# A change to a kernel

A Trainium2 kernel in raw Bass. Each change is traced through the code before it is run; then its result is given, and at the end why.

## The inputs

From the reference program:

~~~python
kernel_name = 'mk_xattn_ffn_d1_seqx_r2_4c7ecb'
~~~

The reference program's inputs, by name, type and shape:

~~~text
x: float32 [16, 512, 512]
ctx_1024: float32 [16, 77, 512]
L0_xattn_w_sim: float32 [1536]
L0_xattn_b_sim: float32 [1]
L0_xattn_W_qv: float32 [2048, 512]
L0_xattn_b_qv: float32 [512]
L0_ffn_W1: float32 [512, 2048]
L0_ffn_b1: float32 [2048]
L0_ffn_quantum_phases: float32 [2048]
L0_ffn_quantum_weights_real: float32 [2048]
L0_ffn_quantum_weights_imag: float32 [2048]
L0_ffn_W2: float32 [2048, 512]
L0_ffn_b2: float32 [512]
~~~

## The kernel

This version passes the check below. Parts that the changes do not touch are left out, as marked.

~~~python
from contextlib import ExitStack
import numpy as np
import concourse.bass as bass
from concourse import mybir
ALU = mybir.AluOpType
ACT = mybir.ActivationFunctionType
AX = mybir.AxisListType
F32 = mybir.dt.float32
F32R = mybir.dt.float32r
P = 128
TWO_PI = 2 * np.pi
TURN = 1 / TWO_PI
TWO_PI_BELOW = float(np.nextafter(np.float32(TWO_PI), np.float32(0)))
PI_BELOW = float(np.nextafter(np.float32(np.pi), np.float32(0)))
ROUND = 1.5 * 2.0 ** 23
TP1 = 6.28125
TP2 = float(np.float32(np.round((TWO_PI - TP1) * 2 ** 20) / 2 ** 20))
TP3 = float(np.float32(TWO_PI - TP1 - TP2))
EPS = 1e-5
def xattn_ffn(nc, x, ctx_rows, w_sim, b_sim, W_qv, b_qv, W1, b1, theta, w_real, w_imag, W2, b2, out):
    B, R, D = x.shape
    J = ctx_rows.shape[1]
    F = W1.shape[1]
    C = D // P
    RT = R // P
    FT = F // P
    CR = 112
    CN = B * J // CR
    NV = 4 * FT + 2 * C
    LAG = 3
    NA = 10
    HSCALE = float(0.1 * TURN)
    assert R == 512 and D == 512 and CN * CR == B * J and FT % 4 == 0 and B % 2 == 0
    x_rows = x.rearrange("b (t p) d -> b p t d", p=P)
    out_rows = out.rearrange("b (t p) d -> b p t d", p=P)
    ctx_flat = ctx_rows.rearrange("b j d -> (b j) d")
    w1_dram = W1.rearrange("(c p) f -> p c f", p=P)
    w2_dram = W2.rearrange("(f p) d -> f p d", p=P)
    wqv_dram = W_qv.rearrange("(q c p) d -> q p c d", q=4, p=P)
    w2_split = nc.dram_tensor("w2_split", [FT, P, 2 * D], F32).ap()
    wq_split = nc.dram_tensor("wq_split", [C, P, 2 * D], F32).ap()
    hq_split = nc.dram_tensor("hq_split", [B * J, 2 * D], F32).ap()
    hqw_split = nc.dram_tensor("hqw_split", [B * J, 2 * D], F32).ap()
    g_split = nc.dram_tensor("g_split", [P, 2 * C, B * J], F32).ap()
    v_dram = nc.dram_tensor("v_dram", [B * J, 1], F32).ap()
    with ExitStack() as ctx:
# ... lines 47 to 50 left out
        def sem(name):
            return ctx.enter_context(nc.semaphore(name))
        acc = psum("acc", [P, RT, D])
        hid = psum("hid", [P, 2, R])
        mis = psum("mis", [P, 2, 512])
        w1_sb = sb("w1_sb", [P, C, F])
# ... lines 57 to 62 left out
        X = sb("X", [P, 2, RT, D])
        xin = sb("xin", [P, 2, D])
# ... lines 65 to 69 left out
        w0s = sb("w0s", [P, 2, 2, D], F32R)
# ... lines 71 to 84 left out
        cols = sb("cols", [P, NV])
        phase, wre, wim, b1c = (cols[:, k * FT:(k + 1) * FT] for k in range(4))
        w1c, w3c = (cols[:, 4 * FT + k * C:4 * FT + (k + 1) * C] for k in range(2))
        kth = sb("kth", [P, FT])
        arg = sb("arg", [P, 2, FT])
        trig = sb("trig", [P, 2, FT])
        hbias = sb("hbias", [P, FT])
        camp = sb("camp", [P, FT])
        bsim = sb("bsim", [P, 1])
        vraw = sb("vraw", [P, 2])
        st = sb("st", [P, RT, 6])
        mv = sb("mv", [P, RT, 3])
# ... lines 97 to 102 left out
        eps_t = sb("eps_t", [P, RT])
        rstd = sb("rstd", [P, RT])
        rmax = sb("rmax", [P, RT])
        rsum = sb("rsum", [P, RT])
        rrec = sb("rrec", [P, RT])
        gmax = sb("gmax", [P, 1])
        esum = sb("esum", [P, 1])
        erec = sb("erec", [P, 1])
        hb_raw = sb("hb_raw", [P, C])
        hb = sb("hb", [P, C])
        s_const = sem("s_const"); s_w1 = sem("s_w1"); s_w03 = sem("s_w03"); s_ident0 = sem("s_ident0")
        s_ident = sem("s_ident"); s_chain = sem("s_chain"); s_args = sem("s_args"); s_trig = sem("s_trig")
        s_consts = sem("s_consts"); s_mhalf = sem("s_mhalf"); s_cols = sem("s_cols"); s_w1q_raw = sem("s_w1q_raw")
        s_w1q_hi = sem("s_w1q_hi"); s_w1q_lo = sem("s_w1q_lo")
        c_raw = [sem(f"c_raw{i}") for i in range(2)]; c_hqhi = sem("c_hqhi"); c_hqlo = sem("c_hqlo"); c_vr = sem("c_vr"); c_v = sem("c_v")
        c_stored = [sem(f"c_stored{i}") for i in range(2)]; c_tr = sem("c_tr"); c_thi = sem("c_thi"); c_tlo = sem("c_tlo")
        c_g = sem("c_g"); c_ghi = sem("c_ghi"); c_glo = sem("c_glo"); c_mm = sem("c_mm")
        c_whi = sem("c_whi"); c_wlo = sem("c_wlo")
        r_raw = [sem(f"r_raw{i}") for i in range(2)]; r_hi = sem("r_hi"); r_lo = sem("r_lo")
        r_stored = [sem(f"r_stored{i}") for i in range(2)]
        w1_hi = sem("w1_hi"); w1_lo = sem("w1_lo"); w2_in = [sem(f"w2_in{i}") for i in range(4)]
        hid_done = sem("hid_done"); t_done = sem("t_done"); h2_done = sem("h2_done"); k_done = sem("k_done")
        r_done = sem("r_done"); s_done = sem("s_done"); q_done = sem("q_done")
        act_hi = sem("act_hi"); act_lo = sem("act_lo"); ffn2_done = sem("ffn2_done")
        a_evac = sem("a_evac"); b_evac = sem("b_evac"); out_stored = sem("out_stored")
        ctx_in = sem("ctx_in"); xin_in = [sem(f"xin_in{i}") for i in range(2)]; x_in = sem("x_in")
        wq_in = [sem(f"wq_in{i}") for i in range(2)]
        st1 = sem("st1"); mo1 = sem("mo1"); rs1 = sem("rs1"); xn1 = sem("xn1"); tr1 = sem("tr1")
        t1_hi = sem("t1_hi"); t1_lo = sem("t1_lo"); sim_done = sem("sim_done"); simt_done = sem("simt_done")
        simr_done = sem("simr_done"); rmax_done = sem("rmax_done"); shift_done = sem("shift_done")
        exp_done = sem("exp_done"); rsum_done = sem("rsum_done"); rrec_done = sem("rrec_done")
        prob_done = sem("prob_done"); mbc_done = sem("mbc_done"); gmax_done = sem("gmax_done")
        ebc_done = sem("ebc_done"); erec_done = sem("erec_done"); at_done = sem("at_done")
        at_hi = sem("at_hi"); at_lo = sem("at_lo"); hqh_done = sem("hqh_done"); full_done = sem("full_done")
        hbr_done = sem("hbr_done"); hb_done = sem("hb_done")
        w0t_done = sem("w0t_done"); w0_hi = sem("w0_hi"); w0_lo = sem("w0_lo")
        prt_done = sem("prt_done"); pr_hi = sem("pr_hi"); pr_lo = sem("pr_lo")
        chunk_done = sem("chunk_done"); att_done = sem("att_done")
        xb_done = sem("xb_done"); x2_done = sem("x2_done"); xb2_done = sem("xb2_done")
        st2 = sem("st2"); mo2 = sem("mo2"); rs2 = sem("rs2"); xn2 = sem("xn2"); tr2 = sem("tr2")
        t2_hi = sem("t2_hi"); t2_lo = sem("t2_lo")
        def need(eng, s, count):
            if isinstance(count, int) and count <= 0:
                return
            eng.wait_ge(s, count)
# ... lines 148 to 157 left out
        def context_steps(eng, step):
            step(0, 0, 0, False)
            step(1, 0, 1, False)
            with eng.Fori(1, CN // 2 - 1) as i:
                step(2 * i, i, 0, False)
                step(2 * i + 1, i, 1, False)
            for s in range(CN - 3, CN):
                step(s, s // 2, s % 2, s == CN - 1)
        c_rows = [h2[0:CR, q] for q in range(2)]
        c_split = [prs[0:CR, q] for q in range(2)]
        c_turned = [act[:, 2 * q, :, 0:C * CR] for q in range(2)]
        c_gfull = [ph[:, q, 0:C * CR] for q in range(2)]
        c_gsplit = [act[:, 2 * q + 1, :, 0:C * CR] for q in range(2)]
# ... lines 171 to 177 stand in the diff
            col = lambda v: v.rearrange("(t p) -> t p", p=P)
            at = lambda k, n: tmp_w[k:k + n, 0:P]
            row = lambda v, n: v.rearrange("(a d) -> a d", a=1).to_broadcast([n, D])
            def xin_load(n, t):
                if t < 2:
                    need(sp, tr2, RT * n - 2 + t + 1)
                else:
# ... lines 185 to 192 stand in the diff
                      (at(4 * FT + C, C), col(w_sim[2 * D:3 * D])),
                      (bsim[:], b_sim.rearrange("(a d) -> a d", a=1).to_broadcast([P, 1])),
                      (e_bc[:], row(w_sim[D:2 * D], P)), (bqv_bc[:], row(b_qv, P)), (b2_bc[:], row(b2, P))]
            for dst, src in consts:
                sp.dma_start(dst, src).then_inc(s_const, 16)
            def rows_in(s, q):
                need(sp, c_hqlo, s - 1)
                need(sp, c_vr, s - 1)
# ... lines 201 to 207 stand in the diff
                sp.wait_ge(c_hqlo, s + 1)
                sp.dma_start(hq_split[rows, :], c_split[q].bitcast(F32).rearrange("p a d -> p (a d)")
                             ).then_inc(c_stored[q], 16)
                if ahead:
                    rows_in(s + 2, q)
                settle(sp)
                sp.wait_ge(c_v, s + 1)
                sp.dma_start(v_dram[rows, :], vsum[0:CR, q:q + 1]).then_inc(c_stored[q], 16)
                sp.wait_ge(c_glo, s + 1)
                for a in range(2):
# ... lines 218 to 232 stand in the diff
                sp.dma_start(gs[:].bitcast(F32), g_split[:, :, rows]).then_inc(ctx_in, 16)
                sp.dma_start(vj[0:J], v_dram[rows, :]).then_inc(ctx_in, 16)
                sp.dma_start(hqs[0:J].bitcast(F32).rearrange("p a d -> p (a d)"), hq_split[rows, :]
                             ).then_inc(ctx_in, 16)
                sp.dma_start(hqw[0:J].bitcast(F32).rearrange("p a d -> p (a d)"), hqw_split[rows, :]
                             ).then_inc(ctx_in, 16)
            def weight_in(k, q, src):
                need(sp, r_lo, k - 1)
                sp.dma_start(w_raw[q], src).then_inc(r_raw[q], 16)
            def weight_out(k, q, dst):
                sp.wait_ge(r_lo, k + 1)
                sp.dma_start(dst, w2s[:, q].bitcast(F32).rearrange("p a d -> p (a d)")).then_inc(r_stored[q], 16)
            for q in range(2):
# ... lines 246 to 253 stand in the diff
            def w2_load(b, f):
                g = FT * b + f
# ... lines 256 to 265 stand in the diff
                else:
                    sp.wait_ge(chunk_done, (C - 1) * n + c - 1)
                sp.dma_start(wqs[:, c % 2].bitcast(F32).rearrange("p a d -> p (a d)"), wq_split[c]
                             ).then_inc(wq_in[c % 2], 16)
            def store(b, par):
                sp.wait_ge(b_evac, RT * (b + 1))
                sp.dma_start(out_rows[bass.ds(b, 1)].rearrange("b p t d -> (b p) t d"), X[:, par]
# ... lines 273 to 295 stand in the diff
                wq_load(0, 2)
                wq_load(0, 3)
            def body(b, par, first, last):
                n, pn = b + 1, 1 - par
                for f in range(FT):
                    if f == 0 and not last:
                        xin_load(n, 0)
                        xin_load(n, 1)
                    w2_load(b, f)
                    if f == 0 and not last:
                        ctx_load(n)
                    if f == 3 and not first:
                        store(b - 1, pn)
                    if last:
                        continue
                    if f == 1:
                        xin_load(n, 2)
                        xin_load(n, 3)
                    if f == 5:
                        x_load(n, pn)
                    if f == NA - 2:
                        wq_load(n, 0)
                        wq_load(n, 1)
                    if f == NA:
                        wq_load(n, 2)
                        wq_load(n, 3)
            def rest():
                for t in range(RT):
                    sp.wait_ge(b_evac, RT * (B - 1) + t + 1)
                    sp.dma_start(out_rows[B - 1, :, t], X[:, (B - 1) % 2, t]).then_inc(out_stored, 16)
                sp.wait_ge(out_stored, 16 * (B - 1 + RT))
            batches(sp, attention_first, body, rest)
        @block.tensor
        def _(pe):
# ... lines 330 to 337 left out
            pe.transpose(hid[:, 0, 0:NV], tmp_w[0:NV, 0:P], ident[0:NV, 0:NV]).then_inc(s_cols, 1)
            def turn(s, i, q):
                pe.wait_ge(c_raw[q], 16 * i + 16)
                if not (isinstance(s, int) and s < 2):
                    pe.wait_ge(c_tlo, s - 1)
                    pe.wait_ge(c_g, C * (s - 1))
                for c in range(C):
                    tr = pe.transpose(mis[:, q, c * CR:(c + 1) * CR], c_rows[q][:, c * P:(c + 1) * P],
                                      ident[0:CR, 0:CR])
                tr.then_inc(c_tr, 1)
            def turn_and_multiply(s, i, q, last):
                if not last:
                    turn(s + 1, i + q, 1 - q)
                pe.wait_ge(c_tlo, s + 1)
                if not (isinstance(s, int) and s < 2):
                    pe.wait_ge(c_wlo, s - 1)
                for c in range(C):
                    hq = c_turned[q][:, :, c * CR:(c + 1) * CR]
                    w = w1q[:, :, c]
                    three(hid[0:CR, q], hq[:, 0], hq[:, 1], w[:, 0], w[:, 1], c == 0, c == C - 1,
                          c_mm if c == C - 1 else None)
            def hidden(b, f, par):
                g = FT * b + f
                pe.wait_ge(w1_lo, g + 1)
                need(pe, h2_done, g - 1)
# ... lines 363 to 365 left out
                for c in range(C):
                    three(hid[:, f % 2], w[:, 0, c], w[:, 1, c], T[:, par, 0, c], T[:, par, 1, c],
                          c == 0, c == C - 1, hid_done if c == C - 1 else None)
            def second(b, f, whole):
# ... lines 370 to 374 left out
                for t in range(RT):
                    if f == 0:
                        need(pe, b_evac, RT * (b - 1) + t + 1)
# ... lines 378 to 382 left out
            def transpose_rows(n, t, ready, done, left):
                pe.wait_ge(ready, RT * n + t + 1)
                need(pe, *left)
                for c in range(C):
                    tr = pe.transpose(mis[:, t % 2, c * P:(c + 1) * P], xin[:, t % 2, c * P:(c + 1) * P], ident[:])
                tr.then_inc(done, 1)
            def tr_first(n, t):
                transpose_rows(n, t, xn1, tr1, (t2_lo, RT * n - 2 + t + 1) if t < 2 else (t1_lo, RT * n + t - 1))
# ... lines 391 to 455 left out
            def attention_first():
                pe.wait_ge(c_g, C * CN)
# ... lines 458 to 465 left out
            def body(b, par, first, last):
                n, pn = b + 1, 1 - par
                for f in range(FT):
                    if f != NA + 1 or last:
                        hidden(b, f, par)
                    if f == 1 and not last:
                        tr_first(n, 0)
                        tr_first(n, 1)
                    if f == 6 and not last:
                        spread_max(n)
                    if f == NA - 1 and not last:
                        hq_hat(n, 0)
                    if f == NA and not last:
# ... lines 479 to 481 left out
                    if f == NA + 1 and not last:
                        continue
                    if f == NA + 2 and not last:
                        second(b, NA - LAG, False)
                        second(b, NA - LAG + 1, False)
                    if f >= LAG:
                        second(b, f - LAG, last)
                    elif not first:
                        second(b - 1, FT + f - LAG, False)
                    if last:
# ... lines 492 to 506 left out
                        tr_second(n, 3)
            def rest():
                for f in range(FT - LAG, FT):
                    second(B - 1, f, True)
            batches(pe, attention_first, body, rest)
        @block.scalar
        def _(sc):
            def turned_high(n, t, par, ready, done):
                sc.wait_ge(ready, RT * n + t + 1)
                nc.scalar.copy(T[:, par, 0, :, t * P:(t + 1) * P],
                               mis[:, t % 2].rearrange("p (c r) -> p c r", c=C)).then_inc(done, 1)
            for c in range(C):
# ... lines 519 to 528 stand in the diff
                nc.scalar.copy(c_split[q][:, 0], c_rows[q]).then_inc(c_hqhi, 1)
                sc.wait_ge(c_tr, s + 1)
                need(sc, c_mm, s - 1)
                nc.scalar.copy(c_turned[q][:, 0], mis[:, q, 0:C * CR]).then_inc(c_thi, 1)
                need(sc, c_glo, s - 1)
                for c in range(2):
                    nc.scalar.activation(c_gfull[q][:, c * CR:(c + 1) * CR], mis[:, q, c * CR:(c + 1) * CR],
                                         ACT.Identity, bias=w1c[:, c:c + 1], scale=w3c[:, c:c + 1]
# ... lines 537 to 544 stand in the diff
                    sc.wait_ge(hid_done, g - 1)
                nc.scalar.copy(w1s[:, f % 2, 0], w1_sb[:, :, f * P:(f + 1) * P]).then_inc(w1_hi, 1)
            def phase_and_hidden(b, f):
                g = FT * b + f
                sc.wait_ge(hid_done, g + 1)
                need(sc, q_done, g - 1)
                nc.scalar.activation(ph[:, f % 2], hid[:, f % 2], ACT.Identity, bias=hbias[:, f:f + 1],
                                     scale=HSCALE).then_inc(t_done, 1)
                need(sc, act_lo, g - 1)
                nc.scalar.activation(h2[:, f % 2], hid[:, f % 2], ACT.Identity, bias=b1c[:, f:f + 1],
                                     scale=1.0).then_inc(h2_done, 1)
            def relu_high(g, f):
                sc.wait_ge(q_done, g + 1)
                need(sc, ffn2_done, g - 3)
                nc.scalar.activation(act[:, f % 4, 0], h2[:, f % 2], ACT.Relu).then_inc(act_hi, 1)
            def sine(b, f):
                sc.wait_ge(r_done, FT * b + f + 1)
                nc.scalar.activation(ph[:, f % 2], ph[:, f % 2], ACT.Sin, scale=TWO_PI_BELOW).then_inc(s_done, 1)
            def sim_bias(n):
                sc.wait_ge(sim_done, n + 1)
                nc.scalar.activation(simt[:], mis[0:J, 0], ACT.Identity, bias=vj[0:J], scale=1.0
                                     ).then_inc(simt_done, 1)
            def exponentials(n):
                sc.wait_ge(shift_done, n + 1)
                nc.scalar.activation(prob[:], prob[:], ACT.Exp).then_inc(exp_done, 1)
                sc.wait_ge(gmax_done, n + 1)
                nc.scalar.activation(e_bc[:], mis[:, 0], ACT.Exp, bias=gmax[:], scale=1.0, accum_out=esum[:]
                                     ).then_inc(ebc_done, 1)
            def prob_high(n):
                sc.wait_ge(at_done, n + 1)
                nc.scalar.copy(at_s[:, 0], mis[0:J, 1]).then_inc(at_hi, 1)
            def w0_high(n, c):
                sc.wait_ge(w0t_done, C * n + c + 1)
                nc.scalar.copy(w0s[:, c % 2, 0], tmp_w[:]).then_inc(w0_hi, 1)
            def pr_high(n, c):
                sc.wait_ge(prt_done, C * n + c + 1)
                nc.scalar.copy(prs[:, c % 2, 0], full[:, c]).then_inc(pr_hi, 1)
            def attention_first():
# ... lines 583 to 588 stand in the diff
                sc.wait_ge(s_w1, 16)
                w1_high(0, 0, True)
                w1_high(1, 1, True)
                for t in range(RT):
                    turned_high(0, t, 0, tr2, t2_hi)
            def body(b, par, first, last):
                n, pn = b + 1, 1 - par
                for f in range(FT):
                    g = FT * b + f
                    phase_and_hidden(b, f)
                    if f > 0 or not first:
                        relu_high(g - 1, (f - 1) % FT)
                    if f < FT - 2 or not last:
                        w1_high(g + 2, (f + 2) % FT, False)
                    sine(b, f)
                    if last:
                        continue
                    if f == 1:
                        turned_high(n, 0, pn, tr1, t1_hi)
                        turned_high(n, 1, pn, tr1, t1_hi)
                    if f == 3:
                        turned_high(n, 2, pn, tr1, t1_hi)
                        turned_high(n, 3, pn, tr1, t1_hi)
# ... lines 612 to 628 left out
                        turned_high(n, 2, pn, tr2, t2_hi)
                        turned_high(n, 3, pn, tr2, t2_hi)
            def rest():
                relu_high(FT * B - 1, FT - 1)
            batches(sc, attention_first, body, rest)
        @block.vector
        def _(ve):
            chain = [0]
            def link(ins):
                chain[0] += 1
                ins.then_inc(s_chain, 1)
                ve.wait_ge(s_chain, chain[0])
# ... lines 641 to 692 stand in the diff
                need(ve, c_vr, s)
                ve.tensor_tensor_reduce(out=tmp_w[0:CR], in0=c_rows[q], in1=e_bc[0:CR], scale=1.0, scalar=0.0,
                                        op0=ALU.mult, op1=ALU.add, accum_out=vraw[0:CR, q:q + 1]
                                        ).then_inc(c_vr, 1)
                ve.wait_ge(c_g, C * s + 2)
                low(c_turned[q][:, 1], mis[:, q, 0:C * CR], c_turned[q][:, 0]).then_inc(c_tlo, 1)
                ve.wait_ge(c_vr, s + 1)
                ve.tensor_tensor(vsum[0:CR, q:q + 1], vraw[0:CR, q:q + 1], bsim[0:CR], ALU.add).then_inc(c_v, 1)
                for c in range(2, C):
                    ve.tensor_scalar(c_gfull[q][:, c * CR:(c + 1) * CR], mis[:, q, c * CR:(c + 1) * CR],
# ... lines 703 to 710 stand in the diff
                ve.wait_ge(s_done, g + 1)
                ve.scalar_tensor_tensor(out=h2[:, f % 2], in0=ph[:, f % 2], scalar=camp[:, f:f + 1],
                                        in1=h2[:, f % 2], op0=ALU.mult, op1=ALU.add).then_inc(q_done, 1)
            def reduce_phase(b, f):
                g = FT * b + f
                ve.wait_ge(t_done, g + 1)
                need(ve, r_done, g)
                ve.tensor_scalar(kk[:], ph[:, f % 2], ROUND, -ROUND, ALU.add, ALU.add).then_inc(k_done, 1)
                ve.wait_ge(k_done, g + 1)
                ve.tensor_tensor(ph[:, f % 2], ph[:, f % 2], kk[:], ALU.subtract).then_inc(r_done, 1)
            def relu_low(g, f):
                ve.wait_ge(act_hi, g + 1)
                ve.scalar_tensor_tensor(out=act[:, f % 4, 1], in0=h2[:, f % 2], scalar=0.0,
                                        in1=act[:, f % 4, 0].bitcast(F32), op0=ALU.max, op1=ALU.subtract
                                        ).then_inc(act_lo, 1)
            def row_max(n):
                ve.wait_ge(simr_done, n + 1)
                s = mis[:, 1, 0:RT * J].rearrange("p (t j) -> p t j", t=RT)
                ve.tensor_reduce(rmax[:], s, AX.X, ALU.max).then_inc(rmax_done, 1)
                ve.wait_ge(rmax_done, n + 1)
                ve.tensor_tensor(prob[:], s, rmax[:].unsqueeze(2).to_broadcast([P, RT, J]), ALU.subtract
                                 ).then_inc(shift_done, 1)
            def probabilities(n):
                ve.wait_ge(mbc_done, n + 1)
                ve.tensor_reduce(gmax[:], mis[:, 0], AX.X, ALU.max, negate=True).then_inc(gmax_done, 1)
                ve.wait_ge(exp_done, n + 1)
                ve.tensor_reduce(rsum[:], prob[:], AX.X, ALU.add).then_inc(rsum_done, 1)
# ... lines 738 to 740 left out
                ve.tensor_tensor(prob[:], prob[:], rrec[:].unsqueeze(2).to_broadcast([P, RT, J]), ALU.mult
# ... lines 742 to 744 left out
            def prob_low(n):
                ve.wait_ge(at_hi, n + 1)
                low(at_s[:, 1], mis[0:J, 1], at_s[:, 0]).then_inc(at_lo, 1)
            def row_mean(n):
                for c in range(C):
                    ve.wait_ge(full_done, C * n + c + 1)
                    need(ve, w0_lo if c == 0 else hbr_done, C * n + c)
                    ve.tensor_tensor_reduce(out=tmp_w[:], in0=full[:, c], in1=e_bc[:], scale=1.0, scalar=0.0,
                                            op0=ALU.mult, op1=ALU.add, accum_out=hb_raw[:, c:c + 1]
# ... lines 754 to 756 left out
                ve.tensor_scalar(hb[:], hb_raw[:], erec[:], None, ALU.mult).then_inc(hb_done, 1)
            def w0_chunk(n, c):
                if c == 0:
                    ve.wait_ge(hb_done, n + 1)
                need(ve, w0_lo, C * n + c)
                ve.scalar_tensor_tensor(out=tmp_w[:], in0=w3_sb[:, c], scalar=hb[:, c:c + 1], in1=w0_sb[:, c],
                                        op0=ALU.mult, op1=ALU.add).then_inc(w0t_done, 1)
            def w0_low(n, c):
                ve.wait_ge(w0_hi, C * n + c + 1)
                low(w0s[:, c % 2, 1], tmp_w[:], w0s[:, c % 2, 0]).then_inc(w0_lo, 1)
            def pr_chunk(n, c):
                ve.wait_ge(hqh_done, C * n + c + 1)
                ve.tensor_tensor(full[:, c], mis[:, c % 2], full[:, c], ALU.mult).then_inc(prt_done, 1)
            def pr_low_(n, c):
                ve.wait_ge(pr_hi, C * n + c + 1)
                low(prs[:, c % 2, 1], full[:, c], prs[:, c % 2, 0]).then_inc(pr_lo, 1)
# ... lines 773 to 779 left out
            def evacuate(par, t, done):
                ve.tensor_tensor(X[:, par, t], X[:, par, t], acc[:, t], ALU.add).then_inc(done, 1)
# ... lines 782 to 786 left out
            def stats_second(n, par):
                for t in range(RT):
                    ve.wait_ge(x2_done, RT * n + t + 1)
                    ve.bn_stats(st[:, t], X[:, par, t]).then_inc(st2, 1)
            def norm_second(n, par, t):
# ... lines 792 to 794 left out
                ve.tensor_scalar(xin[:, t % 2], X[:, par, t], mv[:, t, 1:2], rstd[:, t:t + 1],
                                 ALU.subtract, ALU.mult).then_inc(xn2, 1)
            def add_first_part(b, par):
                ve.wait_ge(xb2_done, b + 1)
                ve.wait_ge(ffn2_done, FT * b + NA - LAG)
                for t in range(RT):
                    evacuate(par, t, a_evac)
            def add_last_part(b, par, whole):
                ve.wait_ge(ffn2_done, FT * (b + 1))
                if whole:
                    ve.wait_ge(xb2_done, b + 1)
                else:
                    ve.wait_ge(a_evac, RT * (b + 1))
                for t in range(RT):
                    evacuate(par, t, b_evac)
            def attention_first():
# ... lines 811 to 816 stand in the diff
                add_attention(0, 0)
                stats_second(0, 0)
                for t in range(RT):
                    norm_second(0, 0, t)
                    if t >= 1:
                        turned_low(0, t - 1, 0, t2_hi, t2_lo)
                turned_low(0, RT - 1, 0, t2_hi, t2_lo)
            def body(b, par, first, last):
                n, pn = b + 1, 1 - par
                for f in range(FT):
                    g = FT * b + f
                    if f == NA and not last:
# ... lines 829 to 831 left out
                    if f == 0 and not last:
                        stats_first(n, 0)
                        stats_first(n, 1)
                    if f == 1 and not last:
                        norm_first(n, 0)
                        norm_first(n, 1)
                    if f == 3 and not last:
                        norm_first(n, 2)
                        norm_first(n, 3)
                    if f == NA + 1 and not last:
                        stats_second(n, pn)
                    if f == NA + 3 and not last:
                        norm_second(n, pn, 0)
                        norm_second(n, pn, 1)
                    if f == NA + 4 and not last:
# ... lines 847 to 852 left out
                    if last:
# ... lines 854 to 857 left out
                    if f == 2:
                        stats_first(n, 2)
                        stats_first(n, 3)
# ... lines 861 to 890 left out
        def _(po):
# ... lines 892 to 902 left out
            def w1_low(g, f):
                po.wait_ge(w1_hi, g + 1)
                po.tensor_tensor(w1s[:, f % 2, 1], w1_sb[:, :, f * P:(f + 1) * P], w1s[:, f % 2, 0].bitcast(F32),
                                 ALU.subtract).then_inc(w1_lo, 1)
            def moments(t0, t1, stats_done, stats_count, step, count, done):
                po.wait_ge(stats_done, stats_count)
                halves = st[:, t0:t1].rearrange("p t (h k) -> p t h k", h=2)
                po.tensor_tensor(mv[:, t0:t1], halves[:, :, 0], halves[:, :, 1], ALU.add).then_inc(step, 1)
                po.tensor_tensor(dev[:, t0:t1], halves[:, :, 0, 1], halves[:, :, 1, 1], ALU.subtract).then_inc(step, 1)
                po.wait_ge(step, count - 3)
                po.tensor_tensor(mv[:, t0:t1], mv[:, t0:t1], mscale[:, t0:t1], ALU.mult).then_inc(step, 1)
                po.tensor_tensor(dev[:, t0:t1], dev[:, t0:t1], dev[:, t0:t1], ALU.mult).then_inc(step, 1)
                po.wait_ge(step, count - 1)
                po.tensor_tensor(dev[:, t0:t1], dev[:, t0:t1], quarter[:, t0:t1], ALU.mult).then_inc(step, 1)
                po.wait_ge(step, count)
                po.tensor_tensor(vareps[:, t0:t1], mv[:, t0:t1, 2], dev[:, t0:t1], ALU.add).then_inc(step, 1)
                po.wait_ge(step, count + 1)
                po.tensor_tensor(vareps[:, t0:t1], vareps[:, t0:t1], eps_t[:, t0:t1], ALU.add).then_inc(step, 1)
                po.wait_ge(step, count + 2)
                po.tensor_tensor(rstd[:, t0:t1], vareps[:, t0:t1], mhalf[:, t0:t1], ALU.pow).then_inc(done, 1)
            def deviation_first(n, half):
                moments(2 * half, 2 * half + 2, st1, RT * n + 2 * half + 2, mo1, 7 * (2 * n + half) + 5, rs1)
            def deviation_second(n):
                moments(0, RT, st2, RT * (n + 1), mo2, 7 * n + 5, rs2)
            def whole(n, c, par):
                if c == 0:
                    need(po, pr_lo, C * n)
                    po.wait_ge(t1_lo, RT * (n + 1))
                po.tensor_tensor(full[:, c], T[:, par, 0, c].bitcast(F32), T[:, par, 1, c].bitcast(F32), ALU.add
                                 ).then_inc(full_done, 1)
            def weight_split(k, q, i):
                po.wait_ge(r_raw[q], 16 * i + 16)
                need(po, r_stored[q], 16 * i)
                po.tensor_tensor(w2s[:, q, 0], w_raw[q], ones[:].to_broadcast([P, D]), ALU.mult).then_inc(r_hi, 1)
                po.wait_ge(r_hi, k + 1)
                po.tensor_tensor(w2s[:, q, 1], w_raw[q], w2s[:, q, 0].bitcast(F32), ALU.subtract).then_inc(r_lo, 1)
            def rows_low(s, i, q, last):
                po.wait_ge(c_hqhi, s + 1)
                po.tensor_tensor(c_split[q][:, 1], c_rows[q], c_split[q][:, 0].bitcast(F32), ALU.subtract
                                 ).then_inc(c_hqlo, 1)
                weight_split(s, q, i)
            def add_bqv(n, par):
                po.wait_ge(x_in, 16 * (n + 1))
                po.tensor_tensor(X[:, par], X[:, par], bqv_bc[:].unsqueeze(1).to_broadcast([P, RT, D]), ALU.add
                                 ).then_inc(xb_done, 1)
            def add_b2(n, par):
                po.wait_ge(xn2, RT * (n + 1))
                po.tensor_tensor(X[:, par], X[:, par], b2_bc[:].unsqueeze(1).to_broadcast([P, RT, D]), ALU.add
                                 ).then_inc(xb2_done, 1)
            deviation_first(0, 0)
            deviation_first(0, 1)
# ... lines 954 to 972 stand in the diff
                    g = FT * b + f
                    if f == 0 and not last:
                        deviation_first(n, 0)
                    if f < FT - 2 or not last:
                        w1_low(g + 2, (f + 2) % FT)
                    if last:
                        continue
                    if f == 2:
                        deviation_first(n, 1)
                    if f in (4, 5):
                        for c in range(2):
# ... lines 984 to 986 left out
                    if f == NA + 1:
                        deviation_second(n)
                    if f == NA + 4:
                        add_b2(n, pn)
# ... lines 991 to 1009 left out
~~~

## The check

Each version is built for the chip and then run in the instruction-level simulator with its race detector on. The run must end, and the outputs must be finite and agree with the reference within bounds. A version can fail by a data race, a semaphore race, a deadlock, NaN or inf, wrong values, a read of memory that it has not written, or a refusal by the build. The simulator fills memory that was never written with NaN and refuses most reads of bytes that still belong to an earlier tile. The race detector takes semaphore waits and drains, with what follows from them, as order. Queue order serves between TensorE's matmuls and transposes, except in the row-tile case below; on another engine it does not order a compute instruction's write after an earlier compute instruction's read, whatever the distance. It also counts as data races, when nothing orders them, two engines on one PSUM bank and 32-partition quadrant, reads included; two matmuls from different row tiles of one tiling mode into one bank and quadrant; and two Pool instructions in which different Q7 cores both read or both write the same 16 partitions, the cores being counted from each operand's start partition. A wait on an engine's compute instruction covers its earlier compute instructions. Most reads of SBUF or PSUM bytes last written under another tensor's name are refused, padding included.

## Change 1, to the kernel above

~~~diff
--- before.py
+++ after.py
@@ -171,7 +171,12 @@
         c_product = [w0s[0:CR, q] for q in range(2)]
         w1q_raw, w1q = w3_sb, T[:, 1]
         w_raw = [X[:, 1, q] for q in range(2)]
-        LATE = [(True, c) for c in range(C)] + [(False, f) for f in range(CN, FT)]
+        Q_STEPS = [0, 1, CN - 3, CN - 2]
+        LATE = range(CN - 4, FT)
+        def step_weights(s, q_source, w2_source):
+            if s in Q_STEPS if isinstance(s, int) else False:
+                return q_source(Q_STEPS.index(s))
+            return w2_source(s - 2 if not (isinstance(s, int) and s == CN - 1) else CN - 5)
         block = ctx.enter_context(nc.Block())
         @block.sync
         def _(sp):
@@ -185,8 +190,11 @@
                     sp.wait_ge(tr1, RT * n + t - 1)
                 sp.dma_start(xin[:, t % 2], x_rows[bass.ds(n, 1), :, t].rearrange("b p d -> (b p) d")
                              ).then_inc(xin_in[t % 2], 16)
-            xin_load(0, 0)
-            xin_load(0, 1)
+            def x_load(n, par):
+                need(sp, out_stored, 16 * (n - 1))
+                sp.dma_start(X[:, par], x_rows[bass.ds(n, 1)].rearrange("b p t d -> (b p) t d")
+                             ).then_inc(x_in, 16)
+            x_load(0, 0)
             sp.dma_start(w1q_raw[:], wqv_dram[1]).then_inc(s_w1q_raw, 16)
             consts = [(at(0, FT), col(theta)), (at(FT, FT), col(w_real)), (at(2 * FT, FT), col(w_imag)),
                       (at(3 * FT, FT), col(b1)), (at(4 * FT, C), col(w_sim[0:D])),
@@ -201,7 +209,12 @@
                 need(sp, c_tr, s - 1)
                 sp.dma_start(c_rows[q], ctx_flat[bass.ds(s * CR, CR), :]).then_inc(c_raw[q], 16)
             def tile_in(s, q):
-                weight_in(s, q, w2_dram[bass.ds(s, 1)].rearrange("f p d -> (f p) d"))
+                weight_in(s, q, step_weights(s, lambda c: wqv_dram[2, :, c], lambda f: w2_dram[bass.ds(f, 1)]
+                                             .rearrange("f p d -> (f p) d")))
+            def product_out(s, q):
+                sp.wait_ge(c_wlo, s + 1)
+                sp.dma_start(hqw_split[bass.ds(s * CR, CR), :],
+                             c_product[q].bitcast(F32).rearrange("p a d -> p (a d)")).then_inc(c_stored[q], 16)
             def rows_step(s, i, q, last):
                 ahead = not (isinstance(s, int) and s + 2 >= CN)
                 rows = bass.ds(s * CR, CR)
@@ -218,15 +231,17 @@
                     sp.dma_start(g_split[:, a * C:(a + 1) * C, rows],
                                  c_gsplit[q][:, a].bitcast(F32).rearrange("p (c j) -> p c j", c=C)
                                  ).then_inc(c_stored[q], 16)
-                weight_out(s, q, w2_split[bass.ds(s, 1)].rearrange("f p d -> (f p) d"))
+                weight_out(s, q, step_weights(s, lambda c: wq_split[c], lambda f: w2_split[bass.ds(f, 1)]
+                                              .rearrange("f p d -> (f p) d")))
                 if ahead:
                     tile_in(s + 2, q)
-                sp.wait_ge(c_wlo, s + 1)
-                sp.dma_start(hqw_split[rows, :], c_product[q].bitcast(F32).rearrange("p a d -> p (a d)")
-                             ).then_inc(c_stored[q], 16)
+                if not (isinstance(s, int) and s == 0):
+                    product_out(s - 1, 1 - q)
                 if isinstance(s, int) and s == 1:
                     sp.wait_ge(c_stored[0], 16 * 5)
                     ctx_load(0)
+                if last:
+                    product_out(s, q)
             def ctx_load(n):
                 need(sp, att_done, RT * n)
                 rows = bass.ds(n * J, J)
@@ -246,8 +261,6 @@
                 rows_in(q, q)
                 tile_in(q, q)
             sp.dma_start(w0_sb[:], wqv_dram[0]).then_inc(s_w03, 16)
-            xin_load(0, 2)
-            xin_load(0, 3)
             sp.wait_ge(s_w1q_lo, C)
             sp.dma_start(w3_sb[:], wqv_dram[3]).then_inc(s_w03, 16)
             context_steps(sp, rows_step)
@@ -256,10 +269,6 @@
                 need(sp, ffn2_done, g - 3)
                 sp.dma_start(w2s[:, f % 4].bitcast(F32).rearrange("p a d -> p (a d)"), w2_split[f]
                              ).then_inc(w2_in[f % 4], 16)
-            def x_load(n, par):
-                need(sp, out_stored, 16 * (n - 1))
-                sp.dma_start(X[:, par], x_rows[bass.ds(n, 1)].rearrange("b p t d -> (b p) t d")
-                             ).then_inc(x_in, 16)
             def wq_load(n, c):
                 if c < 2:
                     need(sp, att_done, RT * n)
@@ -273,23 +282,18 @@
                              ).then_inc(out_stored, 16)
             def attention_first():
                 def late_in(k):
-                    is_q, c = LATE[k]
-                    weight_in(CN + k, (CN + k) % 2, wqv_dram[2, :, c] if is_q else w2_dram[c])
+                    weight_in(CN + k, (CN + k) % 2, w2_dram[LATE[k]])
                 late_in(0)
                 late_in(1)
-                x_load(0, 0)
+                for q in range(2):
+                    sp.wait_ge(r_stored[q], 16 * ((CN - 2 - q) // 2 + 1))
+                wq_load(0, 0)
+                wq_load(0, 1)
+                sp.dma_start(w1_sb[:], w1_dram).then_inc(s_w1, 16)
                 for k in range(len(LATE)):
-                    is_q, c = LATE[k]
-                    weight_out(CN + k, (CN + k) % 2, wq_split[c] if is_q else w2_split[c])
+                    weight_out(CN + k, (CN + k) % 2, w2_split[LATE[k]])
                     if k + 2 < len(LATE):
                         late_in(k + 2)
-                    if k == C - 1:
-                        sp.dma_start(w1_sb[:], w1_dram).then_inc(s_w1, 16)
-                    if k == C:
-                        for q in range(2):
-                            sp.wait_ge(r_stored[q], 16 * ((CN + C + 1 - q) // 2))
-                        wq_load(0, 0)
-                        wq_load(0, 1)
                 for q in range(2):
                     sp.wait_ge(r_stored[q], 16 * ((CN + len(LATE) + 1 - q) // 2))
                     sp.wait_ge(c_stored[q], 16 * 5 * ((CN + 1 - q) // 2))
@@ -519,10 +523,11 @@
                 if c == 0:
                     sc.wait_ge(s_w1q_raw, 16)
                 nc.scalar.copy(w1q[:, 0, c], w1q_raw[:, c]).then_inc(s_w1q_hi, 1)
-            sc.wait_ge(s_args, 1)
-            nc.scalar.activation(trig[:], arg[:], ACT.Sin).then_inc(s_trig, 1)
             for t in range(RT):
                 turned_high(0, t, 0, tr1, t1_hi)
+            def product_high(s, q):
+                sc.wait_ge(c_mm, s + 1)
+                nc.scalar.copy(c_product[q][:, 0], hid[0:CR, q]).then_inc(c_whi, 1)
             def high_parts(s, i, q, last):
                 sc.wait_ge(c_raw[q], 16 * i + 16)
                 need(sc, c_stored[q], 80 * i)
@@ -537,8 +542,10 @@
                                          ).then_inc(c_g, 1)
                 sc.wait_ge(c_g, C * s + C)
                 nc.scalar.copy(c_gsplit[q][:, 0], c_gfull[q]).then_inc(c_ghi, 1)
-                sc.wait_ge(c_mm, s + 1)
-                nc.scalar.copy(c_product[q][:, 0], hid[0:CR, q]).then_inc(c_whi, 1)
+                if not (isinstance(s, int) and s == 0):
+                    product_high(s - 1, 1 - q)
+                if last:
+                    product_high(s, q)
             context_steps(sc, high_parts)
             def w1_high(g, f, fresh):
                 if not fresh:
@@ -583,6 +590,8 @@
                 sim_bias(0)
                 exponentials(0)
                 prob_high(0)
+                sc.wait_ge(s_args, 1)
+                nc.scalar.activation(trig[:], arg[:], ACT.Sin).then_inc(s_trig, 1)
                 for c in range(C):
                     w0_high(0, c)
                     pr_high(0, c)
@@ -641,52 +650,61 @@
             def low(dst, value, high):
                 return ve.tensor_tensor(dst, value, high.bitcast(F32), ALU.subtract)
             def stats_first(n, t):
-                ve.wait_ge(xin_in[t % 2], 16 * (RT // 2 * n + t // 2 + 1))
-                ve.bn_stats(st[:, t], xin[:, t % 2]).then_inc(st1, 1)
+                if isinstance(n, int) and n == 0:
+                    ve.wait_ge(x_in, 16)
+                    ve.bn_stats(st[:, t], X[:, 0, t]).then_inc(st1, 1)
+                else:
+                    ve.wait_ge(xin_in[t % 2], 16 * (RT // 2 * (n - 1) + t // 2 + 1))
+                    ve.bn_stats(st[:, t], xin[:, t % 2]).then_inc(st1, 1)
             def norm_first(n, t):
                 ve.wait_ge(rs1, RT // 2 * n + t // 2 + 1)
-                ve.tensor_scalar(xin[:, t % 2], xin[:, t % 2], mv[:, t, 1:2], rstd[:, t:t + 1],
-                                 ALU.subtract, ALU.mult).then_inc(xn1, 1)
+                at_start = isinstance(n, int) and n == 0
+                if at_start and t >= 2:
+                    ve.wait_ge(tr1, t - 1)
+                ve.tensor_scalar(xin[:, t % 2], X[:, 0, t] if at_start else xin[:, t % 2], mv[:, t, 1:2],
+                                 rstd[:, t:t + 1], ALU.subtract, ALU.mult).then_inc(xn1, 1)
             def turned_low(n, t, par, high_done, done):
                 ve.wait_ge(high_done, RT * n + t + 1)
                 low(T[:, par, 1, :, t * P:(t + 1) * P], mis[:, t % 2].rearrange("p (c r) -> p c r", c=C),
                     T[:, par, 0, :, t * P:(t + 1) * P]).then_inc(done, 1)
-            stats_first(0, 0)
-            stats_first(0, 1)
-            ve.wait_ge(s_cols, 1)
-            link(ve.tensor_copy(cols[:], hid[:, 0, 0:NV]))
-            link(ve.tensor_scalar(kth[:], phase[:], float(TURN), ROUND, ALU.mult, ALU.add))
-            link(ve.tensor_scalar(kth[:], kth[:], -ROUND, None, ALU.add))
-            for part in (TP1, TP2, TP3):
-                link(ve.scalar_tensor_tensor(out=phase[:], in0=kth[:], scalar=-part, in1=phase[:],
+            def phases():
+                link(ve.tensor_scalar(kth[:], phase[:], float(TURN), ROUND, ALU.mult, ALU.add))
+                link(ve.tensor_scalar(kth[:], kth[:], -ROUND, None, ALU.add))
+                for part in (TP1, TP2, TP3):
+                    link(ve.scalar_tensor_tensor(out=phase[:], in0=kth[:], scalar=-part, in1=phase[:],
+                                                 op0=ALU.mult, op1=ALU.add))
+                link(ve.tensor_scalar(arg[:, 0], phase[:], PI_BELOW, -PI_BELOW, ALU.min, ALU.max))
+                link(ve.scalar_tensor_tensor(out=arg[:, 1], in0=arg[:, 0], scalar=-1.0, in1=arg[:, 0],
+                                             op0=ALU.mult, op1=ALU.max))
+                link(ve.tensor_scalar(arg[:, 1], arg[:, 1], -1.0, float(np.pi / 2), ALU.mult, ALU.add))
+                ve.tensor_scalar(kth[:], b1c[:], HSCALE, None, ALU.mult).then_inc(s_args, 1)
+                ve.wait_ge(s_args, 1)
+                link(ve.scalar_tensor_tensor(out=hbias[:], in0=phase[:], scalar=float(TURN), in1=kth[:],
                                              op0=ALU.mult, op1=ALU.add))
-            link(ve.tensor_scalar(arg[:, 0], phase[:], PI_BELOW, -PI_BELOW, ALU.min, ALU.max))
-            link(ve.scalar_tensor_tensor(out=arg[:, 1], in0=arg[:, 0], scalar=-1.0, in1=arg[:, 0],
-                                         op0=ALU.mult, op1=ALU.max))
-            link(ve.tensor_scalar(arg[:, 1], arg[:, 1], -1.0, float(np.pi / 2), ALU.mult, ALU.add))
-            ve.tensor_scalar(kth[:], b1c[:], HSCALE, None, ALU.mult).then_inc(s_args, 1)
-            ve.wait_ge(s_args, 1)
-            link(ve.scalar_tensor_tensor(out=hbias[:], in0=phase[:], scalar=float(TURN), in1=kth[:],
-                                         op0=ALU.mult, op1=ALU.add))
-            ve.wait_ge(s_trig, 1)
-            link(ve.tensor_tensor(camp[:], trig[:, 1], wre[:], ALU.mult))
-            link(ve.tensor_tensor(kth[:], trig[:, 0], wim[:], ALU.mult))
-            link(ve.tensor_tensor(camp[:], camp[:], kth[:], ALU.add))
-            link(ve.scalar_tensor_tensor(out=camp[:], in0=camp[:], scalar=0.1, in1=wim[:],
-                                         op0=ALU.mult, op1=ALU.mult))
+                ve.wait_ge(s_trig, 1)
+                link(ve.tensor_tensor(camp[:], trig[:, 1], wre[:], ALU.mult))
+                link(ve.tensor_tensor(kth[:], trig[:, 0], wim[:], ALU.mult))
+                link(ve.tensor_tensor(camp[:], camp[:], kth[:], ALU.add))
+                link(ve.scalar_tensor_tensor(out=camp[:], in0=camp[:], scalar=0.1, in1=wim[:],
+                                             op0=ALU.mult, op1=ALU.mult))
+            for t in range(RT):
+                stats_first(0, t)
             norm_first(0, 0)
             norm_first(0, 1)
             for c in range(C):
                 ve.wait_ge(s_w1q_hi, c + 1)
                 low(w1q[:, 1, c], w1q_raw[:, c], w1q[:, 0, c]).then_inc(s_w1q_lo, 1)
-            stats_first(0, 2)
-            stats_first(0, 3)
             turned_low(0, 0, 0, t1_hi, t1_lo)
             turned_low(0, 1, 0, t1_hi, t1_lo)
             norm_first(0, 2)
             norm_first(0, 3)
+            ve.wait_ge(s_cols, 1)
+            link(ve.tensor_copy(cols[:], hid[:, 0, 0:NV]))
             turned_low(0, 2, 0, t1_hi, t1_lo)
             turned_low(0, 3, 0, t1_hi, t1_lo)
+            def product_low(s, q):
+                ve.wait_ge(c_whi, s + 1)
+                low(c_product[q][:, 1], hid[0:CR, q], c_product[q][:, 0]).then_inc(c_wlo, 1)
             def low_parts(s, i, q, last):
                 ve.wait_ge(c_raw[q], 16 * i + 16)
                 need(ve, c_stored[q], 80 * i)
@@ -703,8 +721,10 @@
                                      w3c[:, c:c + 1], w1c[:, c:c + 1], ALU.mult, ALU.add).then_inc(c_g, 1)
                 ve.wait_ge(c_ghi, s + 1)
                 low(c_gsplit[q][:, 1], c_gfull[q], c_gsplit[q][:, 0]).then_inc(c_glo, 1)
-                ve.wait_ge(c_whi, s + 1)
-                low(c_product[q][:, 1], hid[0:CR, q], c_product[q][:, 0]).then_inc(c_wlo, 1)
+                if not (isinstance(s, int) and s == 0):
+                    product_low(s - 1, 1 - q)
+                if last:
+                    product_low(s, q)
             context_steps(ve, low_parts)
             ve.wait_ge(s_w03, 32)
             def sine_term(g, f):
@@ -811,6 +831,7 @@
                 row_max(0)
                 probabilities(0)
                 prob_low(0)
+                phases()
                 row_mean(0)
                 for c in range(C):
                     chunk(0, c)
@@ -954,19 +975,17 @@
             po.wait_ge(s_const, 160)
             context_steps(po, rows_low)
             def attention_first():
-                for k in range(CN, CN + C):
-                    weight_split(k, k % 2, k // 2)
                 for c in range(C):
                     whole(0, c, 0)
-                for k in range(CN + C, CN + len(LATE)):
+                for k in range(CN, CN + len(LATE)):
                     weight_split(k, k % 2, k // 2)
-                    if k == CN + C + 2:
+                    if k == CN + 3:
                         add_bqv(0, 0)
-                deviation_second(0)
-                add_b2(0, 0)
                 po.wait_ge(s_w1, 16)
                 w1_low(0, 0)
                 w1_low(1, 1)
+                deviation_second(0)
+                add_b2(0, 0)
             def body(b, par, first, last):
                 n, pn = b + 1, 1 - par
                 for f in range(FT):
~~~

### Trace

1. The hunks in order:
 - Hunk 1: `LATE` becomes `range(CN - 4, FT)`; `Q_STEPS` and `step_weights` choose the DRAM tile of a context step.
 - Hunk 2: SP loads `X[:, 0]` with `x_load(0, 0)` (`x_in`) instead of the first `xin` loads.
 - Hunks 3 and 4: `tile_in` and `weight_out` go through `step_weights`; `product_out` (`hqw_split`, `c_stored`) runs one step late.
 - Hunks 5 to 7: xin loads 2 and 3 go, `x_load` moves, and late tiles, `wq_load` and the `w1_sb` load are reordered with new `r_stored` waits.
 - Hunks 8 to 10 (Scalar): the Sin moves to `attention_first`; `product_high` lags a step (`hid`, `c_product`, `c_whi`).
 - Hunks 11 to 13 (Vector): n = 0 statistics read `X[:, 0, t]`; `phases()` moves; `product_low` lags a step (`c_wlo`).
 - Hunk 14 (Pool): splits, `whole`, `w1_low` and `deviation_second` are reordered.

2. Which steps exist? `context_steps` runs 0 and 1, then `Fori(1, CN // 2 - 1)` with steps 2i and 2i+1, then CN-3 to CN-1. An exclusive end makes the last looped step 2(CN//2)-3. Only an odd CN joins without gap or repeat, the last looped step being CN-4. The value of CN follows from the printed lines and shapes: 16·77 // 112 = 11. With CN = 11: 0, 1; i = 1..3 gives 2..7; then 8, 9, 10. `Q_STEPS` = [0, 1, 8, 9].

3. Does the store side cover everything once? `weight_out(s, ...)` gives: s=0 to `wq_split[0]`, s=1 to `wq_split[1]`, s=2..7 to `w2_split[0..5]`, s=8 and 9 to `wq_split[2]` and `[3]`, s=10 to `w2_split[6]` (CN-5). `LATE` begins at 7. Each destination is written exactly once, so the store mapping is sound.

4. Does the load side agree? `tile_in(q, q)` with 0 and 1 loads query chunks 0 and 1. Step 0 calls `tile_in(2, 0)`: integer, `w2_dram[0]`. Step 1 loads tile 3 from `w2_dram[1]`. A middle trip, i = 2, step 4: `tile_in(s + 2, q)` is tile 6, from `w2_dram[4]`, matching the store `w2_split[4]`.
 Last trip, i = 3: step 6 calls `tile_in(8, 0)` and step 7 calls `tile_in(9, 1)`, but here `s + 2` is a loop expression, not an int. The test `s in Q_STEPS if isinstance(s, int) else False` yields False at trace time. The source is then `w2_dram[s - 2]`: W2 tiles 6 and 7. The peeled step 8 has integer s and executes `weight_out` to `wq_split[2]`; step 9 stores to `wq_split[3]`. Step 8 then loads tile 10 from `w2_dram[6]`, which is right. So `wq_split[2]` and `wq_split[3]` receive pieces of W2, and `wqv_dram[2, :, 2]` and `[2, :, 3]` are never loaded by anything.

5. Could a later load repair it? `late_in` handles only `w2_dram[LATE[k]]`, and `wq_load` reads `wq_split[c]` for every batch. Nothing else printed writes `wq_split`. The indices 6 and 7 lie inside W2, and generally CN-5 and CN-4 do where CN-4 is below FT, so the data is finite and in bounds.

6. Does something else fail earlier? Take the new `r_stored` wait at CN = 11: q=0 waits 16·5 while six stores were issued. Could the sixth help meet it? `weight_split` for tile 10 did `need(po, r_stored[q], 16 * i)` with i = 5, that is 80, before `r_lo` let SP issue the sixth. The fifth had landed already, so no foreign increment meets the wait. For q=1 all five are counted.

7. `c_stored` with the lagged product: at step 2 Scalar needs 80 on slot 0. SP gives four stores in step 0 and the fifth by `product_out(0, 0)` in step 1. That waits `c_wlo` 1, from Vector's step 1. Nobody there needs step 2. `ctx_load(0)` follows `product_out(0, 0)` and its wait of 80, and step 2's stores cannot start before Scalar passed 80. No cycle and no mixed increment.

8. `c_product` reuse: `product_high(s - 1, 1 - q)` overwrites what `product_out(s - 3)` stored; Scalar waited for that slot's count at step s-1. For the final one, s = CN-1, the wait at that same step covers CN-3. On `hid`, the PE at step s waits `c_wlo` s-1, which Vector posts at step s-1 after `c_mm` s-1. That progresses, and the other parity uses the other bank.

9. The x path: `norm_first(0, 2)` overwrites `xin[:, 0]` after `tr1` 1, and `norm_first(0, 3)` after `tr1` 2. `add_bqv(0, 0)` rewrites `X[:, 0]` on Pool; `whole(0, 0, 0)` first waited `t1_lo` 4, which follows Vector's reads. For n = 1, `xin_in` is awaited at 16 and 32, equal to its two loads per slot. `w_raw` sits in `X[:, 1]`, apart from this load.

10. Sin and phases: Vector posts `s_args` after `prob_low`, Scalar runs Sin after `prob_high`, then Vector takes `s_trig`; no cycle. `hbias` precedes `w0t_done`, on which Scalar waits. Scalar lost the early `s_args` wait that preceded its use of `w1c`. Now the order must come from `c_tr` through PE. `turned_low(0, 2)`, after the cols copy, reads the bank that `turn(0)` overwrites, so a `t1_lo` wait there would order both; the PE lines are left out, and nothing is concluded from them.

11. Pool's reorder: `w1_low` waits for `w1_hi`, which Scalar issues before needing `tr2`, so moving `deviation_second` behind it does not block. The operands of the moved instructions are SBUF on Pool, and Vector's new source `X[:, 0, t]` is fp32 SBUF.

12. The forecast rests on step 4: on every schedule two of the four query-weight chunks are W2 data. The query side of attention is wrong in all batches, finite and ordered. The possible race in step 10 ranks below it, resting on unprinted lines. The run should end and then disagree with the reference.

Verdict before the run: it gives wrong values (chance of passing: 4 in 100).

### Result

The version failed with a data race.

~~~text
RaceCondition: Single-core race (core 0)
WRITE(w0s) without proper synchronization with prior op READ(w0s) that updates c_stored0 to 480, but this WRITE only waited on c_stored0 >= 400. The prior op is SDMA packets on HWDGE queue of SP (qSPDynamicHW) engines 0,1,2,3,4,5,6,7,8,9,10,11,12,13,14,15 (#105 on engine 0).
Prior Instruction I-266 :  SP DMACopy wait:S[c_wlo]>=11 out=[dt.float32@hqw_split_set+1146880:[[1024, 112], [1, 1024]]] in=[dt.float32@w0s_set:[[2048, 112], [1, 1024]]] queue=qSPDynamicHW mode=Copy oob_is_err=True cce_op=AluOpType.bypass single_packet=False ant_dge_precooked=True  update:S[c_stored0]+=16
Current Instruction I-3871 : ACT TensorCopy wait:S[w0t_done]>=1 out=[dt.float32r@w0s_set:[[2048, 128], [1, 512]]] in=[dt.float32@tmp_w_set:[[512, 128], [1, 512]]]  update:S[w0_hi]++1
~~~

## Trying a fix

The product store of step 10 (`c_wlo` 11, slot 0) reads `w0s` and brings `c_stored0` from 400 to 480. Scalar's `w0_high(0, 0)` rewrites `w0s` knowing only 400. Before the change, Pool's `weight_split(CN, ...)` preceded `whole`: its `r_raw` wait covered a load queued behind that store, and a later packet's write follows an earlier one's read in each ring. Hunk 14 put `whole` first, so the chain through `full_done` and `w0t_done` lost this. Scalar must wait for both slots' full counts, 480 and 400, before `w0_high`; that also covers `prs`, and Vector through `w0_hi`. Step 4's mix-up remains: only steps 0, 1 and CN-1 have integer load and store. Chunk 2 therefore goes to CN-1, chunk 3 to the first late tile.

~~~diff
--- before.py
+++ after.py
@@ -172,10 +172,10 @@
         w1q_raw, w1q = w3_sb, T[:, 1]
         w_raw = [X[:, 1, q] for q in range(2)]
-        Q_STEPS = [0, 1, CN - 3, CN - 2]
-        LATE = range(CN - 4, FT)
+        Q_STEPS = [0, 1, CN - 1]
+        LATE = [(wqv_dram[2, :, C - 1], wq_split[C - 1])] + [(w2_dram[f], w2_split[f]) for f in range(CN - 3, FT)]
         def step_weights(s, q_source, w2_source):
             if s in Q_STEPS if isinstance(s, int) else False:
                 return q_source(Q_STEPS.index(s))
-            return w2_source(s - 2 if not (isinstance(s, int) and s == CN - 1) else CN - 5)
+            return w2_source(s - 2)
         block = ctx.enter_context(nc.Block())
         @block.sync
@@ -283,5 +283,5 @@
             def attention_first():
                 def late_in(k):
-                    weight_in(CN + k, (CN + k) % 2, w2_dram[LATE[k]])
+                    weight_in(CN + k, (CN + k) % 2, LATE[k][0])
                 late_in(0)
                 late_in(1)
@@ -292,5 +292,5 @@
                 sp.dma_start(w1_sb[:], w1_dram).then_inc(s_w1, 16)
                 for k in range(len(LATE)):
-                    weight_out(CN + k, (CN + k) % 2, w2_split[LATE[k]])
+                    weight_out(CN + k, (CN + k) % 2, LATE[k][1])
                     if k + 2 < len(LATE):
                         late_in(k + 2)
@@ -593,4 +593,6 @@
                 sc.wait_ge(s_args, 1)
                 nc.scalar.activation(trig[:], arg[:], ACT.Sin).then_inc(s_trig, 1)
+                for q in range(2):
+                    sc.wait_ge(c_stored[q], 80 * ((CN + 1 - q) // 2))
                 for c in range(C):
                     w0_high(0, c)
~~~

The new waits name the last stores, which SP issues before any attention work, so they cannot block. Steps 2 to 9 now carry W2 tiles 0 to 7, step 10 chunk 2, the late tiles chunk 3 and W2 from 8. The late count is unchanged, so every `r_stored` total stands, and chunks 2 and 3 are read after the final waits. The remaining risk is another buffer that the reorder exposed in lines left out. Chance of passing: 73 in 100.

The patched version passed the check.

The pass bears out both repairs together, though no run tested either alone and the patched version was not run on a chip. The Scalar waits cure the race. The try's count needs a correction: the five stores of step 10 together bring `c_stored0` from 400 to 480, and the product store is the last of them, adding 16. The waits order slightly more than is needed: `w0_high(0, 0)` also waits for slot 1. Waiting in Pool before `whole` would serve too. The second repair keeps two query chunks early, moving the other two to step 10 and the first late tile.

## Why change 1 failed

A DMA may still be reading its source until its completion count, or something ordered after its reads, has been waited for. Several waits of Pool before `whole` gave that before the change: those on `r_raw` for loads 11 to 14, of which the try names the first, tile 13's need of 96 on `r_stored[1]`, met by late store 11, and tile 14's need of 112 on `r_stored[0]`, met by late store 12.

The DMA page of the Trainium skill gives the completion semaphore as the ordering to use, and says that when a later descriptor of the same queue of one engine completes, an earlier one has finished reading. After the change Scalar had waited for neither, so a chip could store overwritten products; how often was not measured.

A step's tile must be chosen alike at load and store. A Python test of `isinstance(s, int)` is settled when the code is built, differently for a peeled step and a looped one.

The trace in hindsight. Step 8 stopped at reuse of `c_product` inside the context loop. Its counts hold, but it never followed the last store out of the loop to `nc.scalar.copy(w0s[:, c % 2, 0], tmp_w[:])`, though `c_product = [w0s[0:CR, q] for q in range(2)]` is printed. Step 11 tested Pool's reorder for blocking and for where the operands lie, and did not ask which order the `weight_split` calls before `whole` had carried. Scalar's last wait, 80·5, is below the final count of 480 both before and after the change. That comparison shows that Scalar's own waits do not cover the last store; following the path through Pool then shows that only the version before the change had the order.

Step 4's second fault is real by the printed code. Its effect on values was not run: the failing run reported the race, and the patched version mends both. The possible race of step 10 was not reported, and the patched version passes with those lines untouched. Step 12 called the data ordered, which the race on `w0s` refutes, and its forecast that the run would end and then disagree with the reference was wrong.

To carry over. When a change moves instructions that carried semaphore waits, or delays a DMA store, follow the last store of each aliased buffer to the first write under its other name. Check that the writer has waited, directly or through other engines, for the store's final count or for something ordered after the store's reads. After finding one fault, keep checking for another that the run may report first.
